# A change to a kernel

A Trainium2 kernel in raw Bass. Each change is traced through the code before it is run; then its result is given, and at the end why.

## The inputs

The reference program's inputs, by name, type and shape:

~~~text
L0_attn_x: float32 [1, 2048, 128]
L0_attn_Wq: float32 [128, 128]
L0_attn_bq: float32 [128]
L0_attn_Wk: float32 [128, 128]
L0_attn_bk: float32 [128]
L0_attn_Wv: float32 [128, 128]
L0_attn_bv: float32 [128]
L0_attn_Wo: float32 [128, 128]
L0_attn_bo: float32 [128]
L0_ffn_router_w: float32 [8, 128]
L0_ffn_expert_gate: float32 [8, 128, 256]
L0_ffn_expert_up: float32 [8, 128, 256]
L0_ffn_expert_down: float32 [8, 256, 128]
L0_ffn_shared_gate: float32 [128, 256]
L0_ffn_shared_up: float32 [128, 256]
L0_ffn_shared_down: float32 [256, 128]
~~~

## The kernel

This version passes the check below. Parts that the changes do not touch are left out, as marked.

~~~python
import struct
from contextlib import ExitStack
import concourse.bass as bass
# ... lines 4 to 9 stand in the diff
P = 128
BLK = 512
TPB = BLK // P
# ... lines 13 to 15 left out
PARTS = 3
LEAD = 8
BANKS = 3
PREPARE = ("x_in", "q_in", "k_in", "v_in")
# ... lines 20 to 24 left out
RING = 8
def make_plan(NB, G):
# ... lines 27 to 34 left out
    step_end, at = {}, 0
# ... lines 36 to 38 left out
    plan, job, pending = [], 0, []
# ... lines 40 to 65 left out
    for kind in PREPARE:
        put((kind, 0))
    unit = quad = 0
    before = 0
# ... lines 70 to 72 left out
        background = [(k, B + 1) for k in PREPARE if B + 1 < NB] + finish
# ... lines 74 to 97 left out
    put(("keep", G * B + G - 1))
    return plan, finish
def block_kernel(nc, x, Wq, bq, Wk, bk, Wv, bv, Wo, bo, router_w, w_gate, w_up, w_down,
                 s_gate, s_up, s_down, out):
    _, T, D = x.shape
    H, HD = 16, 8
    G = H // 4
    NB, NT = T // BLK, T // P
# ... lines 106 to 111 stand in the diff
    VC = HD + 1
    assert D == P and H * HD == D and STACK + PARTS <= KROWS
    plan, tail = make_plan(NB, G)
# ... lines 115 to 146 stand in the diff
        return [it for it in plan if it[0] == kind].index(item) + 1
    ctx = ExitStack()
    with ctx:
        def sb(name, shape, dt):
            return ctx.enter_context(nc.sbuf_tensor(name, shape, dt))
        def sem(name):
            return ctx.enter_context(nc.semaphore(name))
        ident = sb("ident", [P, P], F32)
        ident_bf = sb("ident_bf", [P, P], BF16)
        mask_qk = sb("mask_qk", [P, P], BF16)
        x_sb = sb("x_sb", [P, NT, D], F32)
        xT = sb("xT", [P, 2, BLK], F32)
        wT = sb("wT", [P, 4, D], F32)
        r_nat = sb("r_nat", [E, D], F32)
        rT = sb("rT", [P, E], F32)
        bias_qk = sb("bias_qk", [P, 2], F32)
        bias_vo = sb("bias_vo", [P, 2, D], F32)
        qk_f = sb("qk_f", [P, 2, 2, BLK], F32)
        qk_parts = sb("qk_parts", [P, 2, 2, PARTS, BLK], BF16)
        q_stack = sb("q_stack", [P, 2, H, BLK], BF16)
        k_stack = sb("k_stack", [P, NB, H, BLK], BF16)
# ... lines 168 to 171 left out
        max_parts = sb("max_parts", [P, 2, TPB, PARTS, 4], BF16)
        max_rows = sb("max_rows", [PARTS * 4, 2, BLK], BF16)
        oT = sb("oT", [P, 2, G, BLK], F32)
        w_nat = oT[:, 0, 0, :].rearrange("p (i d) -> p i d", i=4)
        denom_inv = sb("denom_inv", [P, H], F32)
        o_norm = sb("o_norm", [P, H, HD], F32)
        o_normT = sb("o_normT", [P, P], F32)
        y_res = sb("y_res", [P, D], F32)
        stats = sb("stats", [P, 6], F32)
# ... lines 181 to 191 stand in the diff
        best = sb("best", [P, TPB], F32)
# ... lines 193 to 205 stand in the diff
        def bank(it):
            if it == ("x_in", 0):
                return out_ps[:, :]
            if it == ("v_in", 0):
                return score_ps[:, 0, 0, :]
            return ring_ps[:, turn_of[it] % BANKS, :]
        x_loaded = [sem(f"x_loaded{b}") for b in range(NB)]
        proj_loaded = sem("proj_loaded")
        bias_loaded = sem("bias_loaded")
        moe_loaded = sem("moe_loaded")
# ... lines 216 to 218 left out
        consts_ready = sem("consts_ready")
# ... lines 220 to 246 left out
        values_done = sem("values_done")
# ... lines 248 to 254 left out
        y_made = sem("y_made")
        var1_ready = sem("var1_ready")
        rstd1_ready = sem("rstd1_ready")
        var2_ready = sem("var2_ready")
        rstd2_ready = sem("rstd2_ready")
        x1_turned = sem("x1_turned")
        x1T_kept = sem("x1T_kept")
        logits_read = sem("logits_read")
# ... lines 263 to 277 stand in the diff
        STACKED = 16
        CLEARED = 16
        units_before = {B: sum(1 for it in plan if it[0] == "probs" and it[2] < B) for B in range(NB + 1)}
        def last_quad(s):
            B, g = divmod(s, G)
            return next(it[1:] for it in plan if it[0] == "values" and it[2:] == (B, g, TPB * (B + 1) - 1))
        @block.sync
        def _(sp):
            for i, w in enumerate((Wq, Wk, Wv, Wo)):
                sp.dma_start(w_nat[:, i, :], w).then_inc(proj_loaded, 16)
            sp.dma_start(r_nat[:, :], router_w).then_inc(proj_loaded, 16)
# ... lines 289 to 295 left out
            def stack_q(b):
                sp.wait_ge(q_filled, min(b, 1) + 1)
                if b >= 2:
                    sp.wait_ge(exp_in_ready, units_before[b - 1])
                    sp.dma_start(q_stack[STACK:STACK + PARTS, b % 2, :, :],
                                 q_stack[STACK + PARTS:STACK + 2 * PARTS, b % 2, :, :]).then_inc(q_stacked[b], 16)
                sp.wait_ge(q_sent[b], 16)
                rows = parts_dram[0, b].rearrange("a (o d h) t -> o (a d) (h t)", o=1, d=HD)
                sp.dma_start(q_stack[0:STACK, b % 2, :, :],
                             rows.to_broadcast([PARTS, PARTS * HD, H * BLK])).then_inc(q_stacked[b], 16)
            def stack_k(b):
                sp.wait_ge(k_filled, b + 1)
                sp.wait_ge(k_sent[b], 16)
                for r in range(PARTS):
                    rows = parts_dram[1, b, r].rearrange("(o d h) t -> o d (h t)", o=1, d=HD)
                    sp.dma_start(k_stack[r * PARTS * HD:(r + 1) * PARTS * HD, b, :, :],
                                 rows.to_broadcast([PARTS, HD, H * BLK])).then_inc(k_stacked[b], 16)
            send(0, 0)
# ... lines 314 to 322 stand in the diff
            for it in plan:
                if it[0] == "v_in" and it[1] >= 1:
                    send(0, it[1])
# ... lines 326 to 328 left out
                elif it[0] == "maxrows":
                    s = it[1]
                    B, g = divmod(s, G)
# ... lines 332 to 342 stand in the diff
            pool.memset(mask_qk[:, :], 0.0).then_inc(pool_step, 1)
            pool.wait_ge(pool_step, 2)
            pool.affine_select(out=ident[:, :], in_=ident[:, :], compare_op=ALU.not_equal, fill=1.0,
                               base=0, pattern=[[-1, P]], channel_multiplier=1).then_inc(pool_step, 1)
            pool.wait_ge(pool_step, 3)
            pool.tensor_copy(ident_bf[:, :], ident[:, :]).then_inc(pool_step, 1)
            pool.affine_select(out=mask_qk[:, :], in_=mask_qk[:, :], compare_op=ALU.is_ge, fill=MASKED,
                               base=0, pattern=[[-1, P]], channel_multiplier=1).then_inc(pool_step, 1)
            pool.wait_ge(pool_step, 5)
            for b in range(NB):
                ones_pair = k_stack[64:96, b, :, :].bitcast(F32)
                pool.memset(ones_pair, ONES_PAIR).then_inc(k_filled, 1)
                pool.wait_ge(k_filled, b + 1)
                if b == 0:
                    pool.memset(v_aug[:, :, :], 1.0).then_inc(consts_ready, 1)
                    pool.wait_ge(consts_ready, 1)
                    pool.memset(q_stack[64:96, 1, :, :].bitcast(F32), 0.0).then_inc(q_filled, 1)
# ... lines 360 to 365 stand in the diff
            pool.wait_ge(pool_step, steps)
            pool.wait_ge(bias_loaded, 64)
            for it in plan:
                kind = it[0]
                if kind == "v_in":
                    b = it[1]
                    pool.wait_ge(x_turned, b + 1)
                    here = x_sb[:, TPB * b:TPB * b + TPB, :]
                    pool.tensor_tensor(here, here, bias_vo[:, 1:2, :].to_broadcast([P, TPB, D]),
                                       ALU.add).then_inc(bo_added, 1)
                elif kind == "probs":
                    _, n, B, g, j, i = it
                    if i == 3 and j >= TPB * B:
                        pool.wait_ge(probs_ready, n + 1)
                        first = (n - 3) % RING
                        square = probs[:, first:first + 4, 0:P]
                        pool.affine_select(out=square, in_=square, compare_op=ALU.is_ge, fill=0.0, base=0,
                                           pattern=[[0, 4], [1, P]], channel_multiplier=-1).then_inc(probs_masked, 1)
                elif kind == "out_proj":
                    T0 = it[1]
# ... lines 386 to 394 stand in the diff
            for i, bias in enumerate((bq, bk)):
                act.dma_start(bias_qk[:, i:i + 1], bias.rearrange("(h d) -> d h", d=HD),
                              allow_slow_non_contiguous=True).then_inc(bias_loaded, 16)
            for i, bias in enumerate((bv, bo)):
                act.dma_start(bias_vo[:, i, :], bias.rearrange("(a d) -> a d", a=1).to_broadcast([P, D])
                              ).then_inc(bias_loaded, 16)
            act.wait_ge(w_turned, 1)
            for i in range(2):
                act.activation(wT[:, i, :].rearrange("p (d h) -> p d h", d=HD),
                               score_ps[:, 1, 0, i * D:(i + 1) * D].rearrange("p (h d) -> p d h", d=HD), ACT.Copy).then_inc(w_kept, 1)
            act.activation(wT[:, 2:4, :], score_ps[:, 1, 0, 2 * D:4 * D].rearrange("p (i d) -> p i d", i=2), ACT.Copy).then_inc(w_kept, 1)
            act.wait_ge(w_turned, 2)
            act.activation(rT[:, :], score_ps[:, 1, 1, 0:E], ACT.Copy).then_inc(w_kept, 1)
            act.wait_ge(bias_loaded, 64)
            for it in plan:
# ... lines 410 to 420 left out
                elif kind == "probs":
# ... lines 422 to 426 left out
                    act.activation(probs[:, n % RING, 0:w], bank(it)[:, 0:w], ACT.Exp,
                                   scale=SCALE).then_inc(probs_ready, 1)
                elif kind == "maxrows":
# ... lines 430 to 433 left out
                    act.activation(max_rows[:, s % 2, :], bank(it)[0:4 * PARTS, :], ACT.Copy).then_inc(max_rows_kept, 1)
                elif kind == "keep":
                    s = it[1]
                    B, g = divmod(s, G)
                    act.wait_ge(values_done, upto("values", ("values", *last_quad(s))))
                    if B >= 2:
                        act.wait_ge(heads_turned, TPB * (B - 1))
                    act.activation(oT[:, B % 2, g, :], out_ps[:, :], ACT.Copy).then_inc(out_kept, 1)
                elif kind == "out_turn":
                    act.wait_ge(out_turned, it[1] + 1)
                    if it[1] >= 1:
                        act.wait_ge(out_projected, it[1])
                    act.activation(o_normT[:, :], bank(it)[:, 0:P], ACT.Copy).then_inc(out_turn_kept, 1)
# ... lines 447 to 474 stand in the diff
            def link(ins):
                chain[0] += 1
                ins.then_inc(dve_step, 1)
                dve.wait_ge(dve_step, chain[0])
            def moments_of(which, t, src):
                link(dve.bn_stats(stats[:, :], src))
                link(dve.bn_aggr(moments[:, which, t, :], stats[:, :]))
                return dve.tensor_scalar(rstd[:, which, t:t + 1], moments[:, which, t, 1:2], LN_EPS, None, ALU.add)
            def normalised(which, t, dst, src):
                return dve.tensor_scalar(dst, src, moments[:, which, t, 0:1], rstd[:, which, t:t + 1],
                                         ALU.subtract, ALU.mult)
            dve.memset(q_stack[64:96, 0, :, :].bitcast(F32), 0.0).then_inc(q_filled, 1)
            dve.wait_ge(bias_loaded, 64)
            for it in plan:
# ... lines 489 to 521 left out
                elif kind == "negmax":
                    s = it[1]
                    B = s // G
# ... lines 525 to 560 left out
                elif kind == "route":
                    b = it[1]
                    dve.wait_ge(logits_ready, b + 1)
                    dve.tensor_copy(logits[:, :, :], bank(it)[:, 0:TPB * E].rearrange("p (t e) -> p t e", e=E)).then_inc(logits_read, 1)
                    dve.wait_ge(logits_read, b + 1)
                    if b >= 1:
                        dve.wait_ge(xs_ready, b)
                    dve.tensor_reduce(out=top[:, :], in_=logits[:, :, :], axis=AX.X, op=ALU.max).then_inc(top_ready, 1)
                    dve.wait_ge(top_ready, b + 1)
                    spread = lambda v: v.rearrange("p (t a) -> p t a", a=1).to_broadcast([P, TPB, E])
                    link(dve.tensor_tensor(rank[:, :, :], logits[:, :, :], spread(top[:, :]), ALU.is_equal))
                    if b == 0:
                        dve.wait_ge(consts_ready, 1 + E)
# ... lines 574 to 633 stand in the diff
            mm, turn = pe.matmul, pe.transpose
            pe.wait_ge(pool_step, 5)
            pe.wait_ge(proj_loaded, 16 * 5)
            for i in range(4):
                last = turn(score_ps[:, 1, 0, i * P:(i + 1) * P], w_nat[:, i, :], ident[:, :])
            last.then_inc(w_turned, 1)
            turn(score_ps[:, 1, 1, 0:E], r_nat[:, :], ident[0:E, 0:E]).then_inc(w_turned, 1)
            def wait_bank(it):
                u = turn_of[it] - BANKS
                if u < 0:
                    return
# ... lines 645 to 654 stand in the diff
                    b = it[1]
                    if b >= 1:
                        wait_bank(it)
                    pe.wait_ge(x_loaded[b], 16)
                    for t in range(TPB):
                        last = turn(bank(it)[:, t * P:(t + 1) * P], x_sb[:, TPB * b + t, :], ident[:, :])
                    last.then_inc(x_turned, 1)
                elif kind in ("q_in", "k_in"):
# ... lines 663 to 669 left out
                elif kind == "v_in":
# ... lines 671 to 673 left out
                    for t in range(TPB):
                        last = mm(bank(it)[:, t * P:(t + 1) * P], xT[:, b % 2, t * P:(t + 1) * P], wT[:, 2, :],
# ... lines 676 to 736 left out
                elif kind == "heads_turn":
# ... lines 738 to 741 left out
                    for g in range(G):
                        last = turn(bank(it)[:, g * P:(g + 1) * P], oT[:, B % 2, g, t * P:(t + 1) * P], ident[:, :])
# ... lines 744 to 748 left out
                elif kind == "out_proj":
                    wait_bank(it)
                    pe.wait_ge(out_turn_kept, it[1] + 1)
                    mm(bank(it)[:, 0:D], o_normT[:, :], wT[:, 3, :], start=True, stop=True).then_inc(out_projected, 1)
                elif kind == "x_turn":
# ... lines 754 to 756 left out
                    for t in range(TPB):
                        last = turn(bank(it)[:, t * P:(t + 1) * P], x_sb[:, TPB * b + t, :], ident[:, :])
                    last.then_inc(x1_turned, 1)
                elif kind == "route":
                    b = it[1]
# ... lines 762 to 802 stand in the diff
_OUTS = [((1, 2048, 128), 'float32')]
def kernel(**inputs):
# ... lines 805 to 810 left out
    for name in _INS:
        a = _np.ascontiguousarray(inputs[name])
        arrays[f"in_{name}_dram"] = a
        args.append(nc.dram_tensor(f"in_{name}_dram", a.shape, _mybir.dt.from_np(a.dtype), kind="ExternalInput").ap())
    for i, (shape, dtype) in enumerate(_OUTS):
        dt = _mybir.dt.from_np(_np.dtype(dtype))
        args.append(nc.dram_tensor(f"out_{i}_dram", shape, dt, kind="ExternalOutput").ap())
# ... lines 818 to 821 left out
~~~

## The check

Each version is built for the chip and then run in the instruction-level simulator with its race detector on. The run must end, and the outputs must be finite and agree with the reference within bounds. A version can fail by a data race, a semaphore race, a deadlock, NaN or inf, wrong values, a read of memory that it has not written, or a refusal by the build. The simulator fills memory that was never written with NaN and refuses most reads of bytes that still belong to an earlier tile. The race detector takes semaphore waits and drains, with what follows from them, as order. Queue order serves between TensorE's matmuls and transposes, except in the row-tile case below; on another engine it does not order a compute instruction's write after an earlier compute instruction's read, whatever the distance. It also counts as data races, when nothing orders them, two engines on one PSUM bank and 32-partition quadrant, reads included; two matmuls from different row tiles of one tiling mode into one bank and quadrant; and two Pool instructions in which different Q7 cores both read or both write the same 16 partitions, the cores being counted from each operand's start partition. A wait on an engine's compute instruction covers its earlier compute instructions. Most reads of SBUF or PSUM bytes last written under another tensor's name are refused, padding included.

## Change 1, to the kernel above

~~~diff
--- before.py
+++ after.py
@@ -4,6 +4,8 @@
 from concourse import mybir
 F32 = mybir.dt.float32
 BF16 = mybir.dt.bfloat16
+F16 = mybir.dt.float16
+I32 = mybir.dt.int32
 ALU = mybir.AluOpType
 ACT = mybir.ActivationFunctionType
 AX = mybir.AxisListType
@@ -106,6 +108,7 @@
     E, _, FF = w_gate.shape
     FC = FF // P
     NE = E + 1
+    NX = (T + E * (P - 1)) // P
     SCALE = float(HD) ** -0.5
     STACK = PARTS * PARTS * HD
     KROWS = 96
@@ -115,32 +118,27 @@
     n_jobs = sum(1 for i in plan if i[0] == "scores")
     n_units = sum(1 for i in plan if i[0] == "probs")
     n_quads = sum(1 for i in plan if i[0] == "values")
-    route0 = [("x_turn", 0), ("route", 0), ("xs_turn", 0)]
-    first_q3 = [i for i, it in enumerate(plan) if it[0] == "values" and it[2] == NB - 1][NB * 4]
-    later = [i for i, it in enumerate(plan) if it[0] == "values" and i > first_q3]
-    for n, piece in enumerate(route0):
-        plan.insert(later[20 + 3 * n] + n, piece)
+    first = [i for i, it in enumerate(plan) if it[0] == "values" and it[2] == NB - 1]
+    for n, piece in enumerate((k, b) for b in range(NB - 1) for k in ("x_turn", "route")):
+        plan.insert(first[-14 + 2 * n] + n, piece)
+    shared = [(k, b, *f) for b in range(NB) for k, f in (("shared", (0,)), ("shared", (1,)), ("shared_out", ()))]
     moe = []
+    for piece in tail:
+        moe += [piece] + ([shared.pop(0)] if piece[0] != "norm1" and len(shared) > 5 else [])
+    for piece in (("x_turn", NB - 1), ("route", NB - 1), ("positions",), ("order",)):
+        moe += [piece] + [shared.pop(0)]
+        if piece[0] == "route":
+            moe += [shared.pop(0)]
+    assert len(shared) == 0, shared
+    for k in range(-3, NX + 1):
+        for kind, lag in (("sorted_in", 3), ("gate_up", 2), ("hid_turn", 0), ("expert_out", -1)):
+            if 0 <= k + lag < NX:
+                moe.append((kind, k + lag))
     for b in range(NB):
-        background = list(tail) if b == 0 else []
-        route = [("x_turn", b + 1), ("route", b + 1), ("xs_turn", b + 1)] if b + 1 < NB else []
-        for e in range(NE):
-            moe.append(("hidden", b, e))
-            if (b, e) != (0, 0):
-                moe.append(("down", *((b, e - 1) if e else (b - 1, NE - 1))))
-                if e == 0:
-                    moe.append(("moments2", b - 1))
-            if e == 1 and b:
-                moe.append(("norm2", b - 1))
-            for _ in range(2):
-                if background:
-                    moe.append(background.pop(0))
-            if e in (3, 5, 7) and route:
-                moe.append(route.pop(0))
-    moe += [("down", NB - 1, NE - 1), ("moments2", NB - 1), ("norm2", NB - 1)]
+        moe += [("moments2", b), ("norm2", b)]
     plan = plan + moe
     ring_kinds = ("probs", "q_in", "k_in", "x_in", "v_in", "maxrows", "heads_turn", "out_turn", "out_proj",
-                  "x_turn", "route", "xs_turn", "down")
+                  "x_turn", "route", "shared_out", "positions", "order", "sorted_in", "hid_turn", "expert_out")
     ring_items = [it for it in plan if it[0] in ring_kinds and it not in (("x_in", 0), ("v_in", 0))]
     turn_of = {it: n for n, it in enumerate(ring_items)}
     def upto(kind, item):
@@ -181,11 +179,9 @@
         moments = sb("moments", [P, 2, TPB, 2], F32)
         rstd = sb("rstd", [P, 2, TPB], F32)
         minus_half = sb("minus_half", [P, TPB], F32)
-        wg = sb("wg", [P, NE, FF], F32)
-        wu = sb("wu", [P, NE, FF], F32)
+        w_gu = sb("w_gu", [P, NE, 2 * FF], F32)
         wd = sb("wd", [P, NE, FC, D], F32)
-        x1T = xT
-        xsT = qk_f[:, 0, :, :]
+        x1T = [xT[:, 0, :], xT[:, 1, :], qk_f[:, 0, 0, :], qk_f[:, 0, 1, :]]
         xs = qk_f[:, 1, 0, :].rearrange("p (t d) -> p t d", t=TPB)
         logits = sb("logits", [P, TPB, E], F32)
         top = sb("top", [P, TPB], F32)
@@ -193,13 +189,41 @@
         rank = sb("rank", [P, TPB, E], F32)
         order = sb("order", [P, E], F32)
         score = sb("score", [P, TPB], F32)
-        half_hot = sb("half_hot", [P, 2, TPB, E], F32)
-        after = q_stack[:, :, :, :].rearrange("p a h t -> p (a h t)").bitcast(F32)
-        sig = after[:, 0:2 * BLK].rearrange("p (a n) -> p a n", a=2)
-        hid = after[:, 2 * BLK:6 * BLK].rearrange("p (a n) -> p a n", a=4)
-        acc = after[:, 6 * BLK:8 * BLK].rearrange("p (a t d) -> p a t d", a=2, t=TPB)
-        y_out = after[:, 8 * BLK:10 * BLK].rearrange("p (a t d) -> p a t d", a=2, t=TPB)
+        hot = sb("hot", [P, NT, E], BF16)
+        hot_before = sb("hot_before", [P, NT + 1, E], BF16)
+        after_q = q_stack[:, :, :, :].rearrange("p a h t -> p (a h t)").bitcast(F32)
+        after_k = k_stack[:, :, :, :].rearrange("p b h t -> p (b h t)").bitcast(F32)
+        def carve(region, shapes):
+            at, made = 0, []
+            for *shape, dt in shapes:
+                n = 1
+                for d in shape:
+                    n *= d
+                words = n // 2 if dt in (F16, BF16) else n
+                view = region[:, at:at + words]
+                view = view if dt == F32 else view.bitcast(dt)
+                names = "abc"[:len(shape)]
+                sizes = dict(zip(names, shape))
+                made.append(view.rearrange(f"p ({' '.join(names)}) -> p {' '.join(names)}", **sizes))
+                at += words
+            assert at <= region.shape[1]
+            return made
+        sig, hid = carve(after_q, [(2, BLK, F32), (4, BLK, F32)])
+        (xg, xgT, x_hid, x_hidT, x_out, yg, y_out, place_hot, tile_hot) = carve(after_k, [
+            (NX, D, F32), (4, P, F32), (4, FF, F32), (2, FF, F32), (4, D, F32), (NT, D, F32), (NT, D, F32),
+            (NT, P, F16), (NT, NX + 1, F16)])
+        (column, tile_no, full_tiles, lower, token) = carve(after_q[:, 6 * BLK:], [
+            (P, F32), (NX, F32), (NT, F32), (E, E, F32), (NT, F32)])
+        (counts, n_tiles, start, end, base, expert_f, slot_f, place_f, tile_f, expert_i, slot_i, place_i, tile_i,
+         source_i) = carve(after_q[:, 8 * BLK:], [
+            (E, F32), (E, F32), (E, F32), (E, F32), (E, F32), (NX, F32), (NT, F32), (NT, F32), (NT, F32), (NX, I32),
+            (NT, I32), (NT, I32), (NT, I32), (NX, I32)])
+        (earlier, ones_bf) = carve(after_q[:, 12 * BLK:], [(P, BF16), (P, BF16)])
+        (filled, summed, slots, before) = carve(after_q[:, 10 * BLK:], [
+            (E, NT, F32), (E, E, F32), (NT, E, F32), (NX, E, F32)])
         parts_dram = nc.dram_tensor("parts_dram", (2, NB, PARTS, P, BLK), BF16, kind="Internal").ap()
+        xs_dram = nc.dram_tensor("xs_dram", (T, D), F32, kind="Internal").ap()
+        sorted_dram = nc.dram_tensor("sorted_dram", (NX * P, D), F32, kind="Internal").ap()
         score_ps = ctx.enter_context(nc.psum_tensor("score_ps", [P, 2, 2, BLK], F32))
         ring_ps = ctx.enter_context(nc.psum_tensor("ring_ps", [P, BANKS, BLK], F32))
         out_ps = ctx.enter_context(nc.psum_tensor("out_ps", [P, BLK], F32))
@@ -263,15 +287,36 @@
         top_ready = sem("top_ready")
         score_tanh = sem("score_tanh")
         xs_ready = sem("xs_ready")
-        xs_turned = sem("xs_turned")
-        xsT_kept = sem("xsT_kept")
-        hidden_made = sem("hidden_made")
-        tanh_ready = sem("tanh_ready")
-        hidden_ready = sem("hidden_ready")
-        down_made = sem("down_made")
-        down_added = sem("down_added")
+        xs_stored = [sem(f"xs_stored{b}") for b in range(NB)]
+        hot_ready = sem("hot_ready")
+        hot_summed = sem("hot_summed")
+        mix_consts = sem("mix_consts")
+        shared_made = sem("shared_made")
+        shared_tanh = sem("shared_tanh")
+        shared_ready = sem("shared_ready")
+        shared_out_made = sem("shared_out_made")
+        shared_added = sem("shared_added")
+        positions_made = sem("positions_made")
+        positions_read = sem("positions_read")
+        places_ready = sem("places_ready")
+        experts_ready = sem("experts_ready")
+        order_made = sem("order_made")
+        order_ready = sem("order_ready")
+        gathered = [sem(f"gathered{k}") for k in range(NX)]
+        sorted_turned = sem("sorted_turned")
+        sorted_kept = sem("sorted_kept")
+        gate_up_made = sem("gate_up_made")
+        gate_tanh = sem("gate_tanh")
+        expert_hid_ready = sem("expert_hid_ready")
+        hid_turned = sem("hid_turned")
+        hid_kept = sem("hid_kept")
+        expert_out_made = sem("expert_out_made")
+        expert_out_kept = sem("expert_out_kept")
+        expert_out_stored = [sem(f"expert_out_stored{i}") for i in range(4)]
+        returned = [sem(f"returned{b}") for b in range(NB)]
+        y2_made = sem("y2_made")
         y_ready = sem("y_ready")
-        y_stored = [sem(f"y_stored{i}") for i in range(2)]
+        y_stored = sem("y_stored")
         block = ctx.enter_context(nc.Block())
         x_tiles = x.rearrange("a (n p) d -> p (a n) d", p=P)
         out_tiles = out.rearrange("a (n p) d -> p (a n) d", p=P)
@@ -314,9 +359,10 @@
             send(1, 0)
             stack_q(0)
             stack_k(0)
-            for w, s, dst in ((w_gate, s_gate, wg), (w_up, s_up, wu)):
-                sp.dma_start(dst[:, 0:E, :], w.rearrange("e d f -> d e f")).then_inc(moe_loaded, 16)
-                sp.dma_start(dst[:, E, :], s).then_inc(moe_loaded, 16)
+            for half, (w, s) in enumerate(((w_gate, s_gate), (w_up, s_up))):
+                columns = slice(half * FF, (half + 1) * FF)
+                sp.dma_start(w_gu[:, 0:E, columns], w.rearrange("e d f -> d e f")).then_inc(moe_loaded, 16)
+                sp.dma_start(w_gu[:, E, columns], s).then_inc(moe_loaded, 16)
             for e in range(E):
                 sp.dma_start(wd[:, e, :, :], w_down[e].rearrange("(c p) d -> p c d", p=P)).then_inc(moe_loaded, 16)
             sp.dma_start(wd[:, E, :, :], s_down.rearrange("(c p) d -> p c d", p=P)).then_inc(moe_loaded, 16)
@@ -332,11 +378,21 @@
                     sp.wait_ge(max_rows_kept, s + 1)
                     sp.dma_start(q_stack[STACK:STACK + PARTS, B % 2, 4 * g:4 * g + 4, :],
                                  max_rows[:, s % 2, :]).then_inc(max_rows_placed[s % 2], 16)
-            for b in range(NB):
-                sp.wait_ge(y_ready, b + 1)
-                sp.dma_start(out_tiles[:, TPB * b:TPB * b + TPB, :], y_out[:, b % 2]).then_inc(y_stored[b % 2], 16)
-            for i in range(2):
-                sp.wait_ge(y_stored[i], 16 * NB // 2)
+                elif it[0] == "route":
+                    b = it[1]
+                    sp.wait_ge(xs_ready, b + 1)
+                    sp.dma_start(xs_dram[b * BLK:(b + 1) * BLK, :].rearrange("(t p) d -> p t d", p=P),
+                                 xs[:, :, :]).then_inc(xs_stored[b], 16)
+                elif it[0] == "expert_out":
+                    k = it[1]
+                    sp.wait_ge(expert_out_kept, k + 1)
+                    sp.dma_start(sorted_dram[k * P:(k + 1) * P, :], x_out[:, k % 4, :]).then_inc(expert_out_stored[k % 4], 16)
+                elif it[0] == "norm2":
+                    b = it[1]
+                    sp.wait_ge(y_ready, b + 1)
+                    sp.dma_start(out_tiles[:, TPB * b:TPB * b + TPB, :],
+                                 y_out[:, TPB * b:TPB * b + TPB, :]).then_inc(y_stored, 16)
+            sp.wait_ge(y_stored, 16 * NB)
         @block.gpsimd
         def _(pool):
             pool.memset(ident[:, :], 0.0).then_inc(pool_step, 1)
@@ -360,6 +416,7 @@
                     pool.wait_ge(q_filled, 2)
             for e in range(E):
                 pool.memset(order[:, e:e + 1], float(E - e)).then_inc(consts_ready, 1)
+            pool.memset(hot_before[:, 0, :], 0.0).then_inc(consts_ready, 1)
             steps = 5
             pool.memset(minus_half[:, :], -0.5).then_inc(pool_step, 1)
             steps += 1
@@ -386,9 +443,59 @@
                     pool.wait_ge(var1_ready, T0 + 1)
                     pool.tensor_tensor(rstd[:, 0, T0 % TPB:T0 % TPB + 1], rstd[:, 0, T0 % TPB:T0 % TPB + 1],
                                        minus_half[:, 0:1], ALU.pow).then_inc(rstd1_ready, 1)
+                elif kind == "keep" and it[1] == NB * G - 1:
+                    pool.wait_ge(values_done, n_quads)
+                    pool.iota(column[:, :], [[1, P]], base=0, channel_multiplier=0,
+                              allow_small_or_imprecise_dtypes=True).then_inc(mix_consts, 1)
+                    pool.iota(tile_no[:, :], [[1, NX]], base=0, channel_multiplier=0,
+                              allow_small_or_imprecise_dtypes=True).then_inc(mix_consts, 1)
+                    pool.iota(full_tiles[:, :], [[P, NT]], base=0, channel_multiplier=0,
+                              allow_small_or_imprecise_dtypes=True).then_inc(mix_consts, 1)
+                    pool.iota(token[:, :], [[P, NT]], base=0, channel_multiplier=1,
+                              allow_small_or_imprecise_dtypes=True).then_inc(mix_consts, 1)
+                    pool.memset(lower[:, :, :], 1.0).then_inc(mix_consts, 1)
+                    pool.memset(ones_bf[:, :], 1.0).then_inc(mix_consts, 1)
+                    pool.wait_ge(mix_consts, 6)
+                    pool.affine_select(out=earlier[:, :], in_=ones_bf[:, :], compare_op=ALU.is_ge, fill=0.0, base=-1,
+                                       pattern=[[1, P]], channel_multiplier=-1).then_inc(mix_consts, 1)
+                    pool.affine_select(out=lower[:, :, :], in_=lower[:, :, :], compare_op=ALU.is_ge, fill=0.0,
+                                       base=-1, pattern=[[1, E], [-1, E]], channel_multiplier=0).then_inc(mix_consts, 1)
+                elif kind == "route":
+                    b = it[1]
+                    pool.wait_ge(hot_ready, b + 1)
+                    if b == 0:
+                        pool.wait_ge(consts_ready, 2 + E)
+                    for t in range(TPB * b, TPB * b + TPB):
+                        pool.tensor_tensor(hot_before[:, t + 1, :], hot_before[:, t, :], hot[:, t, :],
+                                           ALU.add).then_inc(hot_summed, 1)
+                        pool.wait_ge(hot_summed, t + 1)
+                elif kind == "order":
+                    pool.wait_ge(order_ready, 1)
+                    for b in range(NB):
+                        pool.wait_ge(xs_stored[b], 16)
+                    for k in range(NX):
+                        pool.indirect_dma_start(
+                            out=xg[:, k, :], out_offset=None, in_=xs_dram[:, :],
+                            in_offset=bass.IndirectOffsetOnAxis(ap=source_i[:, k:k + 1], axis=0),
+                            bounds_check=T - 1).then_inc(gathered[k], 16)
                 elif kind == "moments2":
-                    pool.wait_ge(var2_ready, it[1] + 1)
-                    pool.tensor_tensor(rstd[:, 1, :], rstd[:, 1, :], minus_half[:, :], ALU.pow).then_inc(rstd2_ready, 1)
+                    b = it[1]
+                    if b == 0:
+                        for i in range(4):
+                            pool.wait_ge(expert_out_stored[i], 16 * len(range(i, NX, 4)))
+                        for c in range(NB):
+                            for t in range(TPB * c, TPB * c + TPB):
+                                pool.indirect_dma_start(
+                                    out=yg[:, t, :], out_offset=None, in_=sorted_dram[:, :],
+                                    in_offset=bass.IndirectOffsetOnAxis(ap=slot_i[:, t:t + 1], axis=0),
+                                    bounds_check=NX * P - 1).then_inc(returned[c], 16)
+                            if c:
+                                pool.wait_ge(var2_ready, c)
+                                pool.tensor_tensor(rstd[:, 1, :], rstd[:, 1, :], minus_half[:, :],
+                                                   ALU.pow).then_inc(rstd2_ready, 1)
+                        pool.wait_ge(var2_ready, NB)
+                        pool.tensor_tensor(rstd[:, 1, :], rstd[:, 1, :], minus_half[:, :],
+                                           ALU.pow).then_inc(rstd2_ready, 1)
         @block.scalar
         def _(act):
             act.dma_start(x_sb[:, 0:TPB, :], x_tiles[:, 0:TPB, :]).then_inc(x_loaded[0], 16)
@@ -447,28 +554,44 @@
                 elif kind == "x_turn":
                     b = it[1]
                     act.wait_ge(x1_turned, b + 1)
-                    if b >= 2:
-                        act.wait_ge(hidden_made, (b - 1) * NE * FC)
-                    act.activation(x1T[:, b % 2, :], bank(it), ACT.Copy).then_inc(x1T_kept, 1)
+                    act.activation(x1T[b], bank(it), ACT.Copy).then_inc(x1T_kept, 1)
                 elif kind == "route":
                     b = it[1]
                     act.wait_ge(top_ready, b + 1)
                     act.activation(score[:, :], top[:, :], ACT.Tanh, scale=0.5).then_inc(score_tanh, 1)
-                elif kind == "xs_turn":
-                    b = it[1]
-                    act.wait_ge(xs_turned, b + 1)
-                    if b >= 2:
-                        act.wait_ge(hidden_made, (b - 1) * NE * FC)
-                    act.activation(xsT[:, b % 2, :], bank(it), ACT.Copy).then_inc(xsT_kept, 1)
-                elif kind == "hidden":
-                    _, b, e = it
-                    for f in range(FC):
-                        r = (b * NE + e) * FC + f
-                        act.wait_ge(hidden_made, r + 1)
-                        if r >= 2:
-                            act.wait_ge(hidden_ready, r - 1)
-                        act.activation(sig[:, r % 2, :], score_ps[:, r % 2, 0, :], ACT.Tanh,
-                                       scale=0.5).then_inc(tanh_ready, 1)
+                elif kind == "shared":
+                    _, b, f = it
+                    r = b * FC + f
+                    act.wait_ge(shared_made, r + 1)
+                    if r >= 2:
+                        act.wait_ge(shared_ready, r - 1)
+                    act.activation(sig[:, r % 2, :], score_ps[:, r % 2, 0, :], ACT.Tanh,
+                                   scale=0.5).then_inc(shared_tanh, 1)
+                elif kind == "sorted_in":
+                    k = it[1]
+                    act.wait_ge(sorted_turned, k + 1)
+                    if k >= 4:
+                        act.wait_ge(gate_up_made, k - 3)
+                    act.activation(xgT[:, k % 4, :], bank(it)[:, 0:P], ACT.Copy).then_inc(sorted_kept, 1)
+                elif kind == "gate_up":
+                    k = it[1]
+                    act.wait_ge(gate_up_made, k + 1)
+                    if k >= 4:
+                        act.wait_ge(hid_turned, k - 3)
+                    act.activation(x_hid[:, k % 4, :], score_ps[:, k % 4 // 2, k % 2, 0:FF], ACT.Tanh,
+                                   scale=0.5).then_inc(gate_tanh, 1)
+                elif kind == "hid_turn":
+                    k = it[1]
+                    act.wait_ge(hid_turned, k + 1)
+                    if k >= 2:
+                        act.wait_ge(expert_out_made, k - 1)
+                    act.activation(x_hidT[:, k % 2, :], bank(it)[:, 0:FF], ACT.Copy).then_inc(hid_kept, 1)
+                elif kind == "expert_out":
+                    k = it[1]
+                    act.wait_ge(expert_out_made, k + 1)
+                    if k >= 4:
+                        act.wait_ge(expert_out_stored[k % 4], 16 * (k // 4))
+                    act.activation(x_out[:, k % 4, :], bank(it)[:, 0:D], ACT.Copy, scale=0.5).then_inc(expert_out_kept, 1)
         @block.vector
         def _(dve):
             chain = [0]
@@ -574,60 +697,91 @@
                     link(dve.tensor_tensor(rank[:, :, :], rank[:, :, :],
                                            order[:, :].rearrange("p (a e) -> p a e", a=1).to_broadcast([P, TPB, E]), ALU.mult))
                     link(dve.tensor_reduce(out=best[:, :], in_=rank[:, :, :], axis=AX.X, op=ALU.max))
-                    link(dve.tensor_tensor(rank[:, :, :], rank[:, :, :], spread(best[:, :]), ALU.is_equal))
-                    if b >= 2:
-                        dve.wait_ge(down_added, (b - 1) * NE)
-                    link(dve.tensor_scalar(half_hot[:, b % 2, :, :], rank[:, :, :], 0.5, None, ALU.mult))
+                    dve.tensor_tensor(hot[:, TPB * b:TPB * b + TPB, :], rank[:, :, :], spread(best[:, :]),
+                                      ALU.is_equal).then_inc(hot_ready, 1)
                     dve.wait_ge(score_tanh, b + 1)
                     if b >= 1:
-                        dve.wait_ge(xs_turned, b)
+                        dve.wait_ge(xs_stored[b - 1], 16)
                     link(dve.tensor_scalar(score[:, :], score[:, :], 0.5, 0.5, ALU.mult, ALU.add))
                     for t in range(TPB):
                         last = dve.tensor_scalar(xs[:, t, :], x_sb[:, TPB * b + t, :], score[:, t:t + 1], None, ALU.mult)
                     last.then_inc(xs_ready, 1)
-                elif kind == "hidden":
-                    _, b, e = it
-                    for f in range(FC):
-                        r = (b * NE + e) * FC + f
-                        dve.wait_ge(tanh_ready, r + 1)
-                        link(dve.scalar_tensor_tensor(out=sig[:, r % 2, :], in0=sig[:, r % 2, :], scalar=1.0,
-                                                      in1=score_ps[:, r % 2, 0, :], op0=ALU.add, op1=ALU.mult))
-                        if r >= 2 * FC:
-                            dve.wait_ge(down_made, r // FC - 1)
-                        dve.tensor_tensor(hid[:, r % 4, :], sig[:, r % 2, :], score_ps[:, r % 2, 1, :],
-                                          ALU.mult).then_inc(hidden_ready, 1)
-                elif kind == "down":
-                    _, b, e = it
-                    n = b * NE + e
-                    dve.wait_ge(down_made, n + 1)
-                    if n >= 1:
-                        dve.wait_ge(down_added, n)
-                    if e < E:
-                        for t in range(TPB):
-                            so_far = x_sb[:, TPB * b + t, :] if e == 0 else acc[:, b % 2, t, :]
-                            last = dve.scalar_tensor_tensor(
-                                out=acc[:, b % 2, t, :], in0=bank(it)[:, t * P:(t + 1) * P],
-                                scalar=half_hot[:, b % 2, t, e:e + 1], in1=so_far, op0=ALU.mult, op1=ALU.add)
-                    else:
-                        last = dve.scalar_tensor_tensor(
-                            out=acc[:, b % 2, :, :].rearrange("p t d -> p (t d)"), in0=bank(it), scalar=0.5,
-                            in1=acc[:, b % 2, :, :].rearrange("p t d -> p (t d)"), op0=ALU.mult, op1=ALU.add)
-                    last.then_inc(down_added, 1)
+                elif kind == "shared":
+                    _, b, f = it
+                    r = b * FC + f
+                    dve.wait_ge(shared_tanh, r + 1)
+                    link(dve.scalar_tensor_tensor(out=sig[:, r % 2, :], in0=sig[:, r % 2, :], scalar=1.0,
+                                                  in1=score_ps[:, r % 2, 0, :], op0=ALU.add, op1=ALU.mult))
+                    if r >= 4:
+                        dve.wait_ge(shared_out_made, r // FC - 1)
+                    dve.tensor_tensor(hid[:, r % 4, :], sig[:, r % 2, :], score_ps[:, r % 2, 1, :],
+                                      ALU.mult).then_inc(shared_ready, 1)
+                elif kind == "shared_out":
+                    b = it[1]
+                    dve.wait_ge(shared_out_made, b + 1)
+                    so_far = x_sb[:, TPB * b:TPB * b + TPB, :].rearrange("p t d -> p (t d)")
+                    dve.scalar_tensor_tensor(out=so_far, in0=bank(it), scalar=0.5, in1=so_far,
+                                             op0=ALU.mult, op1=ALU.add).then_inc(shared_added, 1)
+                elif kind == "positions":
+                    dve.wait_ge(positions_made, 1)
+                    dve.wait_ge(mix_consts, 8)
+                    def over(v, n, inner):
+                        m = v.shape[1]
+                        if inner:
+                            return v.rearrange("p (m a) -> p m a", a=1).to_broadcast([P, m, n])
+                        return v.rearrange("p (a m) -> p a m", a=1).to_broadcast([P, n, m])
+                    pos = bank(it)[:, 0:NT * E].rearrange("p (t e) -> p t e", e=E)
+                    link(dve.tensor_copy(counts, bank(it)[:, NT * E:NT * E + E]))
+                    link(dve.tensor_tensor(filled, over(counts, NT, True), over(full_tiles, E, False), ALU.is_gt))
+                    link(dve.tensor_reduce(out=n_tiles, in_=filled, axis=AX.X, op=ALU.add))
+                    link(dve.tensor_tensor(summed, lower, over(n_tiles, E, False), ALU.mult))
+                    link(dve.tensor_reduce(out=start, in_=summed, axis=AX.X, op=ALU.add))
+                    link(dve.tensor_scalar(base, start, float(P), None, ALU.mult))
+                    dve.tensor_tensor(slots, pos, over(base, NT, False), ALU.add).then_inc(positions_read, 1)
+                    dve.wait_ge(positions_read, 1)
+                    link(dve.tensor_tensor(slots, slots, hot[:, :, :], ALU.mult))
+                    link(dve.tensor_reduce(out=slot_f, in_=slots, axis=AX.X, op=ALU.add))
+                    link(dve.tensor_copy(slot_i, slot_f))
+                    link(dve.tensor_scalar(place_i, slot_i, P - 1, None, ALU.bitwise_and))
+                    link(dve.tensor_scalar(tile_i, slot_i, P.bit_length() - 1, None, ALU.logical_shift_right))
+                    link(dve.tensor_copy(place_f, place_i))
+                    link(dve.tensor_copy(tile_f, tile_i))
+                    link(dve.tensor_tensor(tile_hot[:, :, 0:NX], over(tile_f, NX, True), over(tile_no, NT, False), ALU.is_equal))
+                    link(dve.tensor_tensor(tile_hot[:, :, 0:NX], tile_hot[:, :, 0:NX], over(token, NX, True), ALU.mult))
+                    dve.tensor_tensor(place_hot, over(place_f, P, True), over(column, NT, False),
+                                      ALU.is_equal).then_inc(places_ready, 1)
+                    link(dve.tensor_tensor(end, start, n_tiles, ALU.add))
+                    link(dve.tensor_tensor(before, over(tile_no, E, True), over(end, NX, False), ALU.is_ge))
+                    link(dve.tensor_reduce(out=expert_f, in_=before, axis=AX.X, op=ALU.add))
+                    dve.tensor_scalar(expert_i, expert_f, float(E - 1), None, ALU.min).then_inc(experts_ready, 1)
+                elif kind == "order":
+                    dve.wait_ge(order_made, 1)
+                    dve.tensor_copy(source_i, bank(it)[:, 0:NX]).then_inc(order_ready, 1)
+                elif kind == "gate_up":
+                    k = it[1]
+                    dve.wait_ge(gate_tanh, k + 1)
+                    both = score_ps[:, k % 4 // 2, k % 2, :]
+                    link(dve.scalar_tensor_tensor(out=x_hid[:, k % 4, :], in0=x_hid[:, k % 4, :], scalar=1.0,
+                                                  in1=both[:, 0:FF], op0=ALU.add, op1=ALU.mult))
+                    dve.tensor_tensor(x_hid[:, k % 4, :], x_hid[:, k % 4, :], both[:, FF:2 * FF],
+                                      ALU.mult).then_inc(expert_hid_ready, 1)
                 elif kind == "moments2":
                     b = it[1]
-                    dve.wait_ge(down_added, (b + 1) * NE)
+                    dve.wait_ge(returned[b], 16 * TPB)
+                    dve.wait_ge(shared_added, b + 1)
+                    here = x_sb[:, TPB * b:TPB * b + TPB, :]
+                    dve.tensor_tensor(here, here, yg[:, TPB * b:TPB * b + TPB, :], ALU.add).then_inc(y2_made, 1)
+                    dve.wait_ge(y2_made, b + 1)
                     for t in range(TPB):
-                        made = moments_of(1, t, acc[:, b % 2, t, :])
+                        made = moments_of(1, t, x_sb[:, TPB * b + t, :])
                         if t < TPB - 1:
                             link(made)
                     made.then_inc(var2_ready, 1)
                 elif kind == "norm2":
                     b = it[1]
                     dve.wait_ge(rstd2_ready, b + 1)
-                    if b >= 2:
-                        dve.wait_ge(y_stored[b % 2], 16 * (b // 2))
-                    for t in range(TPB):
-                        last = normalised(1, t, y_out[:, b % 2, t, :], acc[:, b % 2, t, :])
+                    for t in range(TPB * b, TPB * b + TPB):
+                        last = normalised(1, t % TPB, y_out[:, t, :], x_sb[:, t, :])
                     last.then_inc(y_ready, 1)
         @block.tensor
         def _(pe):
@@ -645,10 +799,10 @@
                 last = ring_items[u]
                 read = {"probs": probs_ready, "x_in": x_kept, "q_in": q_kept, "k_in": k_kept, "v_in": v_kept,
                         "maxrows": max_rows_kept, "heads_turn": heads_normed, "out_turn": out_turn_kept,
-                        "out_proj": y_made, "x_turn": x1T_kept, "route": logits_read, "xs_turn": xsT_kept,
-                        "down": down_added}[last[0]]
-                number = last[1] * NE + last[2] if last[0] == "down" else last[1]
-                pe.wait_ge(read, number + 1)
+                        "out_proj": y_made, "x_turn": x1T_kept, "route": logits_read,
+                        "shared_out": shared_added, "positions": positions_read, "order": order_ready,
+                        "sorted_in": sorted_kept, "hid_turn": hid_kept, "expert_out": expert_out_kept}[last[0]]
+                pe.wait_ge(read, (last[1] if len(last) > 1 else 0) + 1)
             for it in plan:
                 kind = it[0]
                 if kind == "x_in":
@@ -762,41 +916,78 @@
                     wait_bank(it)
                     pe.wait_ge(x1T_kept, b + 1)
                     for t in range(TPB):
-                        last = mm(bank(it)[:, t * E:(t + 1) * E], x1T[:, b % 2, t * P:(t + 1) * P], rT[:, :],
+                        last = mm(bank(it)[:, t * E:(t + 1) * E], x1T[b][:, t * P:(t + 1) * P], rT[:, :],
                                   start=True, stop=True)
                     last.then_inc(logits_ready, 1)
-                elif kind == "xs_turn":
-                    b = it[1]
-                    wait_bank(it)
-                    pe.wait_ge(xs_ready, b + 1)
-                    for t in range(TPB):
-                        last = turn(bank(it)[:, t * P:(t + 1) * P], xs[:, t, :], ident[:, :])
-                    last.then_inc(xs_turned, 1)
-                elif kind == "hidden":
-                    _, b, e = it
-                    if (b, e) == (0, 0):
+                elif kind == "shared":
+                    _, b, f = it
+                    r = b * FC + f
+                    if r == 0:
                         pe.wait_ge(moe_loaded, 16 * (4 + NE))
                         pe.wait_ge(scores_read, n_jobs)
-                    if e == 0:
-                        pe.wait_ge(xsT_kept, b + 1)
-                    tokens = x1T if e == E else xsT
-                    for f in range(FC):
-                        r = (b * NE + e) * FC + f
-                        if r >= 2:
-                            pe.wait_ge(hidden_ready, r - 1)
-                        mm(score_ps[:, r % 2, 0, :], wg[:, e, f * P:(f + 1) * P], tokens[:, b % 2, :], start=True, stop=True)
-                        mm(score_ps[:, r % 2, 1, :], wu[:, e, f * P:(f + 1) * P], tokens[:, b % 2, :],
-                           start=True, stop=True).then_inc(hidden_made, 1)
-                elif kind == "down":
-                    _, b, e = it
-                    n = b * NE + e
-                    pe.wait_ge(hidden_ready, FC * (n + 1))
-                    wait_bank(it)
+                    if r >= 2:
+                        pe.wait_ge(shared_ready, r - 1)
+                    pe.wait_ge(x1T_kept, b + 1)
+                    for half in range(2):
+                        at = half * FF + f * P
+                        last = mm(score_ps[:, r % 2, half, :], w_gu[:, E, at:at + P], x1T[b], start=True, stop=True)
+                    last.then_inc(shared_made, 1)
+                elif kind == "shared_out":
+                    b = it[1]
+                    wait_bank(it)
+                    pe.wait_ge(shared_ready, FC * (b + 1))
                     for t in range(TPB):
                         for f in range(FC):
-                            last = mm(bank(it)[:, t * P:(t + 1) * P], hid[:, (FC * n + f) % 4, t * P:(t + 1) * P],
-                                      wd[:, e, f, :], start=f == 0, stop=f == FC - 1)
-                    last.then_inc(down_made, 1)
+                            last = mm(bank(it)[:, t * P:(t + 1) * P], hid[:, (FC * b + f) % 4, t * P:(t + 1) * P],
+                                      wd[:, E, f, :], start=f == 0, stop=f == FC - 1)
+                    last.then_inc(shared_out_made, 1)
+                elif kind == "positions":
+                    wait_bank(it)
+                    pe.wait_ge(hot_summed, NT)
+                    pe.wait_ge(mix_consts, 8)
+                    mm(bank(it)[:, 0:NT * E], earlier[:, :], hot[:, :, :].rearrange("p t e -> p (t e)"), start=True, stop=False)
+                    mm(bank(it)[:, 0:NT * E], ones_bf[:, :], hot_before[:, 0:NT, :].rearrange("p t e -> p (t e)"),
+                       start=False, stop=True)
+                    mm(bank(it)[:, NT * E:NT * E + E], ones_bf[:, :], hot_before[:, NT, :],
+                       start=True, stop=True).then_inc(positions_made, 1)
+                elif kind == "order":
+                    wait_bank(it)
+                    pe.wait_ge(places_ready, 1)
+                    for t in range(NT):
+                        last = mm(bank(it)[:, 0:NX], place_hot[:, t, :], tile_hot[:, t, 0:NX], start=t == 0, stop=t == NT - 1)
+                    last.then_inc(order_made, 1)
+                elif kind == "sorted_in":
+                    k = it[1]
+                    wait_bank(it)
+                    pe.wait_ge(gathered[k], 16)
+                    turn(bank(it)[:, 0:P], xg[:, k, :], ident[:, :]).then_inc(sorted_turned, 1)
+                elif kind == "gate_up":
+                    k = it[1]
+                    if k == 0:
+                        pe.wait_ge(experts_ready, 1)
+                        pe.wait_ge(shared_ready, NB * FC)
+                    if k >= 4:
+                        pe.wait_ge(expert_hid_ready, k - 3)
+                    pe.wait_ge(sorted_kept, k + 1)
+                    e = pe.value_load(expert_i[0:1, k:k + 1], min_val=0, max_val=E - 1)
+                    mm(score_ps[:, k % 4 // 2, k % 2, :], xgT[:, k % 4, :], w_gu[:, bass.ds(e, 1), :].rearrange("p a n -> p (a n)"),
+                       start=True, stop=True).then_inc(gate_up_made, 1)
+                elif kind == "hid_turn":
+                    k = it[1]
+                    wait_bank(it)
+                    pe.wait_ge(expert_hid_ready, k + 1)
+                    for f in range(FC):
+                        last = turn(bank(it)[:, f * P:(f + 1) * P], x_hid[:, k % 4, f * P:(f + 1) * P], ident[:, :])
+                    last.then_inc(hid_turned, 1)
+                elif kind == "expert_out":
+                    k = it[1]
+                    wait_bank(it)
+                    pe.wait_ge(hid_kept, k + 1)
+                    e = pe.value_load(expert_i[0:1, k:k + 1], min_val=0, max_val=E - 1)
+                    for f in range(FC):
+                        last = mm(bank(it)[:, 0:D], x_hidT[:, k % 2, f * P:(f + 1) * P],
+                                  wd[:, bass.ds(e, 1), f, :].rearrange("p a n -> p (a n)"), start=f == 0, stop=f == FC - 1)
+                    last.then_inc(expert_out_made, 1)
 _INS = ['L0_attn_x', 'L0_attn_Wq', 'L0_attn_bq', 'L0_attn_Wk', 'L0_attn_bk', 'L0_attn_Wv', 'L0_attn_bv',
         'L0_attn_Wo', 'L0_attn_bo', 'L0_ffn_router_w', 'L0_ffn_expert_gate', 'L0_ffn_expert_up',
         'L0_ffn_expert_down', 'L0_ffn_shared_gate', 'L0_ffn_shared_up', 'L0_ffn_shared_down']
~~~

### Trace

1. The hunks, in diff order.
- F16 and I32 names; NX = (2048 + E·127)//128. With E = 8, which the old items (3, 5, 7) suggest, NX = 23.
- Plan: x_turn/route for blocks 0..2 go among the last values. Shared items, positions, order, a sorted pipeline, then moments2/norm2 follow.
- w_gu replaces wg and wu; x1T gets four buffers; hot, hot_before and carved views of q_stack and k_stack appear, plus two DRAM tensors.
- Semaphores for each new stage.
- SP: weight loads, xs stores, x_out stores, output stores.
- Pool: constants, running counts, gathers, powers.
- ACT, DVE and PE bodies; the wait_bank table.

2. Plan counts. `shared` has 12 items. The tail loop pops while more than 5 remain, so 7 go, through ("shared",2,0), if the tail has at least seven pieces other than norm1 (the assert guards it). Five remain: x_turn takes (2,1), route takes shared_out 2 and (3,0), positions takes (3,1), order takes shared_out 3. Each shared b comes after x_turn b. The inserted pieces use `first[-14 + 2 * n] + n`, n = 0..5, so indices -14..-4 shift correctly. Whether norm1 of block 2 precedes x_turn 2 rests on omitted make_plan lines; no printed line shows otherwise.

3. Do the carved views fit? q_stack is 8192 words: sig and hid take 0..3071, constants 247 words from 3072, the small arrays start at 4096, `filled` and the rest take 504 words from 5120, and the bf16 pair starts at 6144. k_stack is 16384 words: 2944+512+1024+512+512+2048+2048+1024+192 = 10816. No overlap. SBUF growth is about 272 bytes, as w_gu equals wg plus wu.

4. Are old bytes still in use? Pool's constants wait `values_done, n_quads`; PE's scores precede those values. sig is written after shared_made, behind `pe.wait_ge(scores_read, n_jobs)`. place_hot follows `mix_consts, 8`; xg follows order_ready. DMAs into the stacks were consumed by those scores or by the `probs` matmuls.

5. Routing. rank is read by the unlinked hot operation, but `link(dve.tensor_scalar(score...))` follows on DVE and its wait covers it before the next route rewrites rank. top is guarded by xs_ready. consts_ready now totals E+2 = 10; DVE's wait for 9 is met by the nine earlier Pool memsets, in order on one engine, and Pool itself waits 10 before reading hot_before. Each running add waits t+1 before the next. Values stay at most 16, exact in bf16.

6. Positions. mix_consts: four iotas, two memsets, two selects = 8. `earlier` keeps c-p-1 >= 0, an exclusive prefix. Does the second start=True in the same bank damage columns 0..127? The Trainium skill's PSUM page says such a matmul clears bits, not data; the first group has already accumulated both products, so its data stays. `positions_read` releases the bank after counts and pos were read.

7. Index arithmetic. filled compares counts with 0,128,..., giving ceil(count/128); start sums earlier experts; the slot is base plus rank. `bitwise_and` with 127 and a shift by 7 act on int32. Token numbers up to 2047 are exact in fp16, and each (place, tile) receives at most one nonzero term, so source_i is exact; padding gets token 0. Shapes: over(tile_f, NX, True) and over(tile_no, NT, False) are both [P,16,23]. expert_i counts ends at or below k and is capped at E-1. At most 23 tiles are needed, as ceil sums to no more than NX.

8. Shared path. r uses score_ps[:, r%2, :]; PE at r=2 waits shared_ready 1. hid r=4 waits shared_out_made 1. Is the in-place write of x_sb in shared_out ordered after xs and x_turn reads? shared_out_made follows PE's wait on shared_ready, incremented on DVE after route b; for b=3, route 3 precedes (3,0). PE's transposes precede its own increment. Closed.

9. Pipeline first trips: s0; s1,g0; s2,g1; s3,g2,h0; s4,g3,h1,e0; s5,g4,h2,e1. Last: e22 at k=23. ACT at s4 needs gate_up_made 1 (g0 earlier). PE g4 needs expert_hid_ready 1; ACT g4 needs hid_turned 1 (h0 earlier); ACT h2 needs expert_out_made 1 (e0 earlier); ACT e4 needs expert_out_stored[0] at 16. All refer to earlier plan items, so no cycle. Banks k%4 map to four distinct score banks; g0 waits shared_ready 8. Ring slots are released by sorted_kept, hid_kept and expert_out_kept.

10. `value_load` reads expert_i after experts_ready, awaited at k=0. Dynamic slices have one expert, [P,512] (with FF = 256) and [P,128], one bank or less. Could 46 loaded values exhaust registers? The Trainium skill does not say, and the construction of nc is omitted, so this stays a risk without a finding.

11. DRAM order. Gathers wait xs_stored for all blocks and order_ready. Returns wait counts 6,6,6,5 of 16 per slot, so all 23·128 rows are written. Two stores on one expert_out_stored semaphore never overlap, since ACT waits the earlier one before refilling the slot. returned[c] is awaited only at its full 64, and y_stored only at 64.

12. Final norm. Does moments2 b+1 overwrite moments while norm2 b reads? DVE's add increments y2_made and waits for it, covering norm2 b. Pool issues gathers for block c, then waits var2_ready c; DVE norm2 needs rstd2_ready c; gathers for the next block are already issued, so no cycle. The residual is x1 + 0.5·shared + expert rows, the same sum as the removed acc.

13. Weighing: no fault follows from printed lines. The riskiest new access is the dynamic w_gu read on PE, its index closed by `pe.wait_ge(experts_ready, 1)`; unseen are the register supply and the place of norm1 of block 2 in the plan. The forecast is a pass.

Verdict before the run: it passes the check (chance of passing: 75 in 100).

### Result

The version passed the check.

## Why change 1 passed

A near version deadlocked:

~~~text
DeadlockException: Deadlock detected!
simulate(): machine quiescent with 41 timeline(s) still parked — deadlock:
  core 0 I-162: parked on SemWait { wait: SyncWait { sync_type: semaphore, id: 169, ant_name: Some("xs_ready"), wait_mode: sem_ge_imm, wait_value: Some(3), wait_reg: None }, receive_overhead_ns: 0 }
  core 0 I-2637: parked on SemWait { wait: SyncWait { sync_type: semaphore, id: 177, ant_name: Some("shared_made"), wait_mode: sem_ge_imm, wait_value: Some(2), wait_reg: None }, receive_overhead_ns: 8 }
[cut]
~~~

From that version to this one:

~~~diff
--- before.py
+++ after.py
@@ -182,5 +182,5 @@
         w_gu = sb("w_gu", [P, NE, 2 * FF], F32)
         wd = sb("wd", [P, NE, FC, D], F32)
-        x1T = xT
+        x1T = [xT[:, 0, :], xT[:, 1, :], qk_f[:, 0, 0, :], qk_f[:, 0, 1, :]]
         xs = qk_f[:, 1, 0, :].rearrange("p (t d) -> p t d", t=TPB)
         logits = sb("logits", [P, TPB, E], F32)
@@ -555,7 +555,5 @@
                     b = it[1]
                     act.wait_ge(x1_turned, b + 1)
-                    if b >= 2:
-                        act.wait_ge(shared_made, (b - 1) * FC)
-                    act.activation(x1T[:, b % 2, :], bank(it), ACT.Copy).then_inc(x1T_kept, 1)
+                    act.activation(x1T[b], bank(it), ACT.Copy).then_inc(x1T_kept, 1)
                 elif kind == "route":
                     b = it[1]
@@ -919,5 +917,5 @@
                     pe.wait_ge(x1T_kept, b + 1)
                     for t in range(TPB):
-                        last = mm(bank(it)[:, t * E:(t + 1) * E], x1T[:, b % 2, t * P:(t + 1) * P], rT[:, :],
+                        last = mm(bank(it)[:, t * E:(t + 1) * E], x1T[b][:, t * P:(t + 1) * P], rT[:, :],
                                   start=True, stop=True)
                     last.then_inc(logits_ready, 1)
@@ -933,5 +931,5 @@
                     for half in range(2):
                         at = half * FF + f * P
-                        last = mm(score_ps[:, r % 2, half, :], w_gu[:, E, at:at + P], x1T[:, b % 2, :], start=True, stop=True)
+                        last = mm(score_ps[:, r % 2, half, :], w_gu[:, E, at:at + P], x1T[b], start=True, stop=True)
                     last.then_inc(shared_made, 1)
                 elif kind == "shared_out":
~~~

The place most likely to break was the buffer for block 2's `x1T`. The plan inserts `x_turn` and `route` for blocks 0 to 2 among the last values, before any `shared` item. With two buffers, block 2 had to reuse block 0's, so ACT waited `act.wait_ge(shared_made, (b - 1) * FC)`, which is 2 for b = 2 with FC = 2. That increment comes from PE's `shared` items, later in the plan. PE, in its own order, must first issue `route` 2, which waits `pe.wait_ge(x1T_kept, b + 1)`, that is 3, and ACT gives it only after the parked wait. The two wait on each other.

The message fits: one instruction is parked on `shared_made` at 2, and another on `xs_ready` at 3, which is the store after route 2. The ids' engines are not printed; that the first is ACT's copy is likely.

The passing version gives each block its own buffer, `x1T = [xT[:, 0, :], xT[:, 1, :], qk_f[:, 0, 0, :], qk_f[:, 0, 1, :]]`, so `act.activation(x1T[b], bank(it), ACT.Copy)` needs no wait on later work. The rule, from the code: each engine walks one plan in order, so a wait must be met by an item that does not itself stand behind it.

The trace in hindsight. Step 4 comes nearest: it takes the two slices of `qk_f`, but asks only whether old bytes are in use. The removed wait on `hidden_made` and the cycle a two-buffer `x1T` would make were never examined; step 9 tests cycles only in the sorted pipeline, and step 12 only in the final norm.

Recounted: NX is 23 with E = 8, the `after_k` carve 10816 words, slot counts 6, 6, 6, 5.

Steps 2 and 4 rest on left-out lines: the place of norm1 of block 2, and the readers of `qk_f`. E = 8 and FF = 256 were inferred. The pass settles the register doubt of step 10 for build and simulator only; 46 loaded values on a chip are not run.

To carry over. When plan items are moved ahead of the work that frees their buffers, count the live buffers and check that each reuse wait is met by an item earlier in the plan, or at least by one that does not itself stand behind it; otherwise in-order engines deadlock.
